# A change to a kernel

A Trainium2 kernel in Tile for eight cores. Each change is traced through the code before it is run; then its result is given, and at the end why.

## The inputs

From the reference program:

~~~python
kernel_name = 'mk_xattn_ffn_d1_seqx_r4_397407'
~~~

The reference program's inputs, by name, type and shape, before any split over the cores:

~~~text
x: bfloat16 [4, 512, 256]
ctx_1024: bfloat16 [4, 512, 256]
mask_BxS2_ff1: bfloat16 [4, 512]
L0_xattn_wq: bfloat16 [256, 256]
L0_xattn_wk: bfloat16 [256, 256]
L0_xattn_wv: bfloat16 [256, 256]
L0_xattn_ln_gamma: bfloat16 [256]
L0_xattn_ln_beta: bfloat16 [256]
L0_xattn_dense_w: bfloat16 [256, 256]
L0_xattn_dense_b: bfloat16 [256]
L0_ffn_gate_w: bfloat16 [8, 256]
L0_ffn_w1: bfloat16 [8, 1024, 256]
L0_ffn_w2: bfloat16 [8, 256, 1024]
~~~

## The kernel

This version passes the check below.

~~~python
import numpy as np
import ml_dtypes
from concourse import mybir, bass
from concourse.libnrt import PhysicalAddress
from concourse.replica_groups import get_dma_mask_from_physical, logical_to_physical_core_id
AF = mybir.ActivationFunctionType
OP = mybir.AluOpType
BF = mybir.dt.bfloat16
F32 = mybir.dt.float32
ALL = [list(range(8))]
AX = mybir.AxisListType
CAP = 96
NU = CAP // 16
TH = CAP
TH0 = 64
TH1 = 80
PIECES = ((0, 1), (1, 3), (4, 2))
GROUPS = ((0, 0, 128, 4), (1, 0, 64, 5), (1, 64, 128, NU))
def input_shard_spec():
    b = ("core_a", "core_b")
    return {
        "ctx_1024": (b, "hbm", None),
        "mask_BxS2_ff1": (b, "hbm"),
    }
def _consts():
    p = np.arange(128)
    blk = (p[:, None] // 16 == p[None, :] // 16).astype(np.float32)
    tri = (p[:, None] < p[None, :]).astype(np.float32)
    iota8 = np.broadcast_to(np.arange(8)[None, :], (128, 8))
    blkq = ((p[:, None] % 32) // 16 == np.arange(32)[None, :] // 16).astype(np.float32)
    iota_ce = np.broadcast_to(np.repeat(np.arange(1, CAP + 1), 8)[None, :], (128, 8 * CAP))
    iota_ce = np.where(iota_ce > TH, -1, iota_ce)
    a, g, m = p // 32, (p // 4) % 8, p % 4
    perm = np.zeros((128, 128))
    perm[p, g * 16 + a * 4 + m] = 1
    sid = 16 * np.arange(NU)[None, :] + p[:, None] // 8 + 1
    return np.concatenate([blkq, iota8, blk, tri, perm, sid, iota_ce], axis=1).astype(ml_dtypes.bfloat16)
NC1 = 32 + 8 + 3 * 128 + NU
def kernel(tc, ins, outs):
    nc = tc.nc
    V, S, G, T, SP = nc.vector, nc.scalar, nc.gpsimd, nc.tensor, nc.sync
    x, ctx, msk = ins["x"], ins["ctx_1024"], ins["mask_BxS2_ff1"]
    wq, wk, wv = ins["L0_xattn_wq"], ins["L0_xattn_wk"], ins["L0_xattn_wv"]
    gam, bet = ins["L0_xattn_ln_gamma"], ins["L0_xattn_ln_beta"]
    dw, db = ins["L0_xattn_dense_w"], ins["L0_xattn_dense_b"]
    gw, w1, w2 = ins["L0_ffn_gate_w"], ins["L0_ffn_w1"], ins["L0_ffn_w2"]
    out = outs[0]
    cd = nc.inline_tensor(_consts(), name="ktable")
    S.preload_act_table_set("natural_log_exp_and_others")
    def rsqrt(out_ap, in_ap, eps, scale=1.0):
        S.activation(out=out_ap, in_=in_ap, func=AF.Ln, scale=scale, bias=eps)
        S.activation(out=out_ap, in_=out_ap, func=AF.Exp, scale=-0.5)
    with (
        tc.sbuf_pool(name="sb", bufs=1) as sb,
        tc.tile_pool(name="wk2", bufs=2) as wp,
        tc.psum_pool(name="ps", bufs=1) as ps,
        tc.manual_schedule(),
    ):
        def tp():
            return ps.tile([128, 1024], BF, name="tp", tag="tp", bufs=2)
        def mm():
            return ps.tile([128, 512], F32, name="mm", tag="mm", bufs=4)
        def sm():
            return ps.tile([128, 512], F32, name="sm", tag="sm", bufs=1)
        cst = sb.tile([128, NC1 + 8 * CAP], BF, name="cst")
        ones = sb.tile([128, 128], BF, name="ones")
        ident_t = sb.tile([128, 128], BF, name="ident")
        fulls = sb.tile([128, 3], BF, name="fulls")
        thr = sb.tile([128, 1], F32, name="thr")
        sid = sb.tile([128, NU], F32, name="sid")
        pa = sb.tile([128, 128], BF, name="pa")
        pb = sb.tile([128, 128], BF, name="pb")
        warm = sb.tile([128, 512], BF, name="warm")
        ctx_s = sb.tile([128, 2, 256], BF, name="ctx_s")
        x_s = sb.tile([128, 2, 256], BF, name="x_s")
        x_r = sb.tile([128, 2, 256], BF, name="x_r")
        wk_s = sb.tile([128, 2, 256], BF, name="wk_s")
        wv_s = sb.tile([128, 2, 256], BF, name="wv_s")
        wq_s = sb.tile([128, 2, 256], BF, name="wq_s")
        dw_s = sb.tile([128, 2, 256], BF, name="dw_s")
        w1_s = sb.tile([128, 8, 256], BF, name="w1_s")
        w2_s = sb.tile([128, 2, 1024], BF, name="w2_s")
        gw_s = sb.tile([8, 256], BF, name="gw_s")
        msk_s = sb.tile([128, 2], BF, name="msk_s")
        gb = sb.tile([128, 2, 256], BF, name="gb")
        db_s = sb.tile([1, 256], BF, name="db_s")
        KVx = sb.tile([128, 4, 2, 128], BF, name="KVx")
        ident = ident_t[:]
        def keep_warm(n):
            p = ps.tile([128, 512], F32, name="wt", tag="wt", bufs=1)
            for _ in range(n):
                T.matmul(p[:], lhsT=warm[:, 0:128], rhs=warm[:], start=True, stop=True)
        pid = SP.partition_id()
        S.dma_start(out=ctx_s[:], in_=ctx[0, :, :].rearrange("(p j) d -> p j d", j=2))
        S.dma_start(out=wk_s[:], in_=wk[:, :].rearrange("(k p) n -> p k n", p=128))
        S.dma_start(out=wv_s[:], in_=wv[:, :].rearrange("(k p) n -> p k n", p=128))
        xv = x[:, :, :].flatten_outer_dims().rearrange("(s k c i) d -> s c k i d", s=2, k=8, c=8)
        for s_ in range(2):
            SP.dma_start(out=x_s[:, s_, :], in_=xv[s_, pid, :, :, :])
        SP.dma_start(out=wq_s[:], in_=wq[:, :].rearrange("(k p) n -> p k n", p=128))
        SP.dma_start(out=dw_s[:], in_=dw[:, :].rearrange("(k p) n -> p k n", p=128))
        SP.dma_start(out=gw_s[:], in_=gw[:, :])
        SP.dma_start(out=db_s[:], in_=db[:].unsqueeze(0))
        SP.dma_start(out=x_r[:], in_=x[:, :, :].flatten_outer_dims().rearrange("(t p c) d -> c p t d", t=2, c=8)[pid, :, :, :])
        SP.dma_start(out=w1_s[:], in_=w1[pid, :, :].rearrange("(t p) d -> p t d", p=128))
        SP.dma_start(out=w2_s[:], in_=w2[pid, :, :].rearrange("(t p) f -> p t f", p=128))
        V.memset(ones[:], 1.0)
        V.memset(warm[:], 0.0)
        V.memset(fulls[:, 0:1], TH / TH0)
        V.memset(fulls[:, 1:2], TH / TH1)
        V.memset(fulls[0:64, 2:3], TH / TH1)
        V.memset(fulls[64:128, 2:3], 0.0)
        V.memset(thr[0:64], TH1 + 0.5)
        V.memset(thr[64:128], TH + 0.5)
        V.memset(pb[:], -1.0 / 256)
        G.affine_select(out=ident, in_=ones[:], pattern=[[-1, 128]], compare_op=OP.is_equal, fill=0.0, base=0, channel_multiplier=1)
        G.memset(KVx[:], 0.0)
        G.dma_start(out=msk_s[:], in_=msk[0, :].rearrange("(p j) -> p j", j=2))
        G.dma_start(out=gb[:, 0, :], in_=gam[:].partition_broadcast(128))
        G.dma_start(out=gb[:, 1, :], in_=bet[:].partition_broadcast(128))
        G.dma_start(out=cst[:, 0:NC1], in_=cd[:, 0:NC1])
        G.dma_start(out=cst[:, NC1:NC1 + 8 * CAP], in_=cd[:, NC1:NC1 + 8 * CAP])
        V.tensor_tensor(out=pa[:], in0=ident, in1=pb[:], op=OP.add)
        blkq = cst[:, 0:32]
        iota8 = cst[:, 32:40]
        blk = cst[:, 40:168]
        tri = cst[:, 168:296]
        perm = cst[:, 296:424]
        iota_ce = cst[:, NC1:NC1 + 8 * CAP]
        keep_warm(5)
        ctxT = sb.tile([128, 2, 256], BF, name="ctxT")
        for k in range(2):
            p = tp()
            for j in range(2):
                T.transpose(p[:, j * 128:(j + 1) * 128], ctx_s[:, j, k * 128:(k + 1) * 128], ident)
            (V.tensor_copy if k else S.copy)(out=ctxT[:, k, :], in_=p[:, 0:256])
        keep_warm(1)
        em = sb.tile([128, 2], F32, name="em")
        em2 = sb.tile([128, 2], F32, name="em2")
        kp = sb.tile([128, 2, 256], BF, name="kp")
        vv = sb.tile([128, 2, 2, 130], BF, name="vv")
        gq = sb.tile([128, 2, 2, 32], BF, name="gq")
        e2x = sb.tile([128, 2], F32, name="e2x")
        mx_x = sb.tile([128, 2], F32, name="mx_x")
        epx = sb.tile([128, 2], F32, name="epx")
        G.tensor_copy(out=em[:], in_=msk_s[:])
        G.tensor_tensor(out=em2[:], in0=em[:], in1=em[:], op=OP.mult)
        for j in range(2):
            G.tensor_copy(out=vv[:, j, :, 128:129], in_=em[:, j:j + 1].unsqueeze(1).broadcast_to([128, 2, 1]))
            G.tensor_copy(out=vv[:, j, :, 129:130], in_=em2[:, j:j + 1].unsqueeze(1).broadcast_to([128, 2, 1]))
        for q in range(4):
            r = slice(q * 32, (q + 1) * 32)
            G.tensor_tensor(
                out=gq[r, :, :, :].rearrange("p g i n -> p (g i) n"),
                in0=gb[r, :, :].rearrange("p g (i n) -> p (g i) n", i=2)[:, :, q * 32:(q + 1) * 32],
                in1=blkq[r, :].unsqueeze(1).broadcast_to([32, 4, 32]), op=OP.mult)
        G.tensor_copy(out=sid[:], in_=cst[:, 424:424 + NU])
        xb = sb.tile([128, 2, 256], BF, name="xb")
        st = sb.tile([128, 2, 2, 6], F32, name="stk")
        mv = sb.tile([128, 2, 2, 2], F32, name="mvk")
        rr = sb.tile([128, 2, 2], F32, name="rrk")
        nm = sb.tile([128, 2, 2], F32, name="nmk")
        kts = [sb.tile([128, 256], BF, name=f"kt{j}") for j in range(2)]
        def project(w, j):
            p = mm()
            for k in range(2):
                T.matmul(p[:, 0:256], lhsT=ctxT[:, k, j * 128:(j + 1) * 128], rhs=(wk_s, wv_s)[w][:, k, :], start=(k == 0), stop=(k == 1))
            V.bn_stats(out=st[:, w, j, :], in_=p[:, 0:256])
            V.bn_aggr(out=mv[:, w, j, :], in_=st[:, w, j, :])
            return p
        w1T = sb.tile([128, 2, 1024], BF, name="w1T")
        w2T = sb.tile([128, 8, 256], BF, name="w2T")
        def w_transposes(n):
            p = ps.tile([128, 1024], BF, name="wt", tag="mm", bufs=4)
            for t in range(8):
                src = w1_s[:, t, n * 128:(n + 1) * 128] if n < 2 else w2_s[:, t % 2, ((n - 2) * 4 + t // 2) * 128:((n - 2) * 4 + t // 2 + 1) * 128]
                T.transpose(p[:, t * 128:(t + 1) * 128], src, ident)
            return p
        def w_evac(p, n, h, E):
            dst = (w1T[:, n, :] if n < 2 else w2T[:, (n - 2) * 4:(n - 1) * 4, :].rearrange("p t d -> p (t d)"))[:, h * 512:(h + 1) * 512]
            (S.copy if E is S else E.tensor_copy)(out=dst, in_=p[:, h * 512:(h + 1) * 512])
        gpf = sb.tile([128, 2, 2], F32, name="gpf")
        stq = sb.tile([128, 2, 6], F32, name="stq")
        mvq = sb.tile([128, 2, 2], F32, name="mvq")
        rsq = sb.tile([128, 2], F32, name="rsq")
        nmq = sb.tile([128, 2], F32, name="nmq")
        qn = [sb.tile([128, 256], BF, name=f"qn{t}") for t in range(2)]
        rd = sb.tile([128, 2], F32, name="rd")
        dwc = [sb.tile([128, 512], BF, name=f"dwc{k}") for k in range(2)]
        dbc = sb.tile([1, 512], BF, name="dbc")
        gc = sb.tile([8, 256], BF, name="gc")
        rg = sb.tile([8, 1], F32, name="rg")
        rb = sb.tile([1, 1], F32, name="rb")
        gT = sb.tile([128, 2, 8], BF, name="gT")
        junk8 = sb.tile([8, 256], BF, name="junk8")
        xT = sb.tile([128, 2, 256], BF, name="xT")
        wq_c = sb.tile([128, 2, 256], BF, name="wq_c")
        pk = [project(0, j) for j in range(2)]
        px = tp()
        for k in range(2):
            for s_ in range(2):
                T.transpose(px[:, (k * 2 + s_) * 128:(k * 2 + s_ + 1) * 128], x_s[:, s_, k * 128:(k + 1) * 128], ident)
        for s_ in range(2):
            junk = wp.tile([128, 256], BF, name="junk")
            S.activation(out=junk[:], in_=x_s[:, s_, :], func=AF.Square, scale=1e-3 / 16, accum_out=e2x[:, s_:s_ + 1])
        pv = [project(1, j) for j in range(2)]
        rsqrt(rr[:, 0, :], mv[:, 0, :, 1], 1e-6)
        S.copy(out=xT[:].rearrange("p k t -> p (k t)"), in_=px[:, 0:512])
        wqp = ps.tile([128, 512], F32, name="wqp", tag="tp", bufs=2)
        for i in range(2):
            for k in range(2):
                T.matmul(wqp[:, i * 256:(i + 1) * 256], lhsT=(pa if i == k else pb)[:], rhs=wq_s[:, k, :], start=(k == 0), stop=(k == 1))
        V.scalar_tensor_tensor(out=nm[:, 0, :], in0=mv[:, 0, :, 0], scalar=-1.0, in1=rr[:, 0, :], op0=OP.mult, op1=OP.mult)
        S.activation(out=kts[0][:], in_=pk[0][:, 0:256], func=AF.Identity, scale=rr[:, 0, 0:1], bias=nm[:, 0, 0:1])
        V.tensor_scalar(out=kts[1][:], in0=pk[1][:, 0:256], scalar1=rr[:, 0, 1:2], scalar2=nm[:, 0, 1:2], op0=OP.mult, op1=OP.add)
        gps = ps.tile([128, 512], F32, name="gps", tag="wt", bufs=1)
        for s_ in range(2):
            for k in range(2):
                T.matmul(gps[:, 4 + s_:5 + s_], lhsT=xT[:, k, s_ * 128:(s_ + 1) * 128], rhs=pb[:, 0:1], start=(k == 0), stop=(k == 1))
        for g in range(2):
            for i in range(2):
                T.matmul(gps[:, g * 2 + i:g * 2 + i + 1], lhsT=gb[0:1, g, i * 128:(i + 1) * 128], rhs=ones[0:1, 0:1], start=True, stop=True)
        S.activation(out=rr[:, 1, :], in_=mv[:, 1, :, 1], func=AF.Ln, bias=1e-6)
        S.activation(out=mx_x[:], in_=gps[:, 4:6], func=AF.Copy, scale=1e-3)
        S.copy(out=gpf[:, 0, :], in_=gps[:, 0:2])
        S.activation(out=gpf[:, 1, :], in_=gps[:, 2:4], func=AF.Copy, bias=1e-6)
        S.activation(out=rr[:, 1, :], in_=rr[:, 1, :], func=AF.Exp, scale=-0.5)
        G.tensor_tensor(out=mx_x[:], in0=mx_x[:], in1=mx_x[:], op=OP.mult)
        G.tensor_tensor(out=epx[:], in0=e2x[:], in1=mx_x[:], op=OP.subtract)
        G.tensor_scalar(out=epx[:], in0=epx[:], scalar1=0.0, scalar2=1e-11, op0=OP.max, op1=OP.add)
        S.copy(out=wq_c[:].rearrange("p k t -> p (k t)"), in_=wqp[:])
        qps = [sm(), ps.tile([128, 512], F32, name="qps1", tag="tp", bufs=2)]
        for s_ in range(2):
            for k in range(2):
                T.matmul(qps[s_][:, 0:256], lhsT=xT[:, k, s_ * 128:(s_ + 1) * 128], rhs=wq_c[:, k, :], start=(k == 0), stop=(k == 1))
        V.tensor_tensor(out=kts[1][:], in0=kts[1][:], in1=gb[:, 0, :], op=OP.mult)
        V.tensor_tensor(out=kts[0][:], in0=kts[0][:], in1=gb[:, 0, :], op=OP.mult)
        V.tensor_tensor(out=rr[:, 1, :], in0=rr[:, 1, :], in1=em2[:], op=OP.mult)
        V.tensor_tensor(out=kts[0][:], in0=kts[0][:], in1=gb[:, 1, :], op=OP.add)
        V.scalar_tensor_tensor(out=nm[:, 1, :], in0=mv[:, 1, :, 0], scalar=-1.0, in1=rr[:, 1, :], op0=OP.mult, op1=OP.mult)
        V.tensor_tensor(out=kts[1][:], in0=kts[1][:], in1=gb[:, 1, :], op=OP.add)
        for j in range(2):
            V.tensor_scalar(out=kp[:, j, :], in0=kts[j][:], scalar1=0.0, scalar2=1e-6, op0=OP.max, op1=OP.add)
        for j in range(2):
            S.activation(out=vv[:, j, :, 0:128], in_=pv[j][:, 0:256].rearrange("p (i n) -> p i n", i=2), func=AF.Identity, scale=rr[:, 1, j:j + 1], bias=nm[:, 1, j:j + 1])
        for s_ in range(2):
            V.bn_stats(out=stq[:, s_, :], in_=qps[s_][:, 0:256])
        for s_ in range(2):
            V.bn_aggr(out=mvq[:, s_, :], in_=stq[:, s_, :])
        kvp = mm()
        for j in range(2):
            for i in range(2):
                T.matmul(kvp[:, i * 130:(i + 1) * 130], lhsT=kp[:, j, i * 128:(i + 1) * 128], rhs=vv[:, j, i, :], start=(j == 0 and i == 0), stop=(j == 1), skip_group_check=True)
        kvv = kvp[:, 0:260].rearrange("p (i n) -> p i n", i=2)
        kvt = sb.tile([128, 2, 32], F32, name="kvt")
        kvb = sb.tile([128, 2, 34], BF, name="kvb")
        for s_ in range(2):
            S.activation(out=rsq[:, s_:s_ + 1], in_=mvq[:, s_, 1:2], func=AF.Ln, bias=epx[:, s_:s_ + 1])
        S.activation(out=rsq[:], in_=rsq[:], func=AF.Exp, scale=-0.5)
        for q in range(4):
            r = slice(q * 32, (q + 1) * 32)
            V.tensor_tensor(out=kvt[r, :, :], in0=kvv[r, :, q * 32:(q + 1) * 32], in1=gq[r, 0, :, :], op=OP.mult)
        V.scalar_tensor_tensor(out=nmq[:], in0=mvq[:, :, 0], scalar=-1.0, in1=rsq[:], op0=OP.mult, op1=OP.mult)
        V.tensor_copy(out=kvb[:, :, 32:34], in_=kvv[:, :, 128:130])
        for i in range(2):
            V.scalar_tensor_tensor(out=kvb[:, i, 0:32], in0=gq[:, 1, i, :], scalar=kvv[:, i, 129:130], in1=kvt[:, i, :], op0=OP.mult, op1=OP.add)
        V.tensor_scalar(out=qn[1][:], in0=qps[1][:, 0:256], scalar1=rsq[:, 1:2], scalar2=nmq[:, 1:2], op0=OP.mult, op1=OP.add)
        ekv = sb.tile([128, 8, 68], BF, name="ekv")
        with tc.collective(replica_groups=ALL, shared_outs=[ekv[:]], sems=1) as cc:
            cc.remote_dma_broadcast_einops(ekv[:], kvb[:].rearrange("p i n -> p (i n)"), remote_sem=cc.sems[0], repeat="R p f -> S p R f")
            cc.wait_inc(cc.sems[0], 16, acquire=[ekv[:]])
        S.activation(out=qn[0][:], in_=qps[0][:, 0:256], func=AF.Identity, scale=rsq[:, 0:1], bias=nmq[:, 0:1])
        for k in range(2):
            junk = wp.tile([128, 256], BF, name="junk")
            S.activation(out=junk[:], in_=dw_s[:, k, :], func=AF.Copy, scale=1.0 / 256, accum_out=rd[:, k:k + 1])
        S.activation(out=junk8[0:1, :], in_=db_s[:], func=AF.Copy, scale=1.0 / 256, accum_out=rb[:])
        G.tensor_scalar(out=dwc[0][:, 0:256], in0=dw_s[:, 0, :], scalar1=rd[:, 0:1], scalar2=None, op0=OP.subtract)
        wt0 = w_transposes(0)
        w_evac(wt0, 0, 0, V)
        pq = [tp(), tp()]
        for s_ in range(2):
            for i in range(2):
                T.transpose(pq[i][:, s_ * 128:(s_ + 1) * 128], qn[s_][:, i * 128:(i + 1) * 128], ident)
        zq = [sb.tile([128, 16, 4, 4], BF, name=f"zq{i}") for i in range(2)]
        q1 = sb.tile([128, 16, 4, 2, 4], BF, name="q1")
        for i in range(2):
            zo, zi = zq[i][:].rearrange("p a b m -> p b m a"), pq[i][:, 0:256].rearrange("p (b m a) -> p b m a", b=4, m=4)
            if i:
                V.tensor_scalar(out=zo, in0=zi, scalar1=gpf[:, 0, i:i + 1], scalar2=gpf[:, 1, i:i + 1], op0=OP.mult, op1=OP.add)
            else:
                S.activation(out=zo, in_=zi, func=AF.Identity, scale=gpf[:, 0, i:i + 1], bias=gpf[:, 1, i:i + 1])
        wt1 = w_transposes(1)
        ek = ekv[:].rearrange("p (b s) (i n) -> p b s i n", b=4, i=2)
        kss = sb.tile([128, 4, 2], F32, name="kss")
        V.tensor_tensor(out=kss[:], in0=ek[:, :, 0, :, 32], in1=ek[:, :, 1, :, 32], op=OP.add)
        for i in (1, 0):
            V.tensor_scalar(out=q1[:].rearrange("p a b h m -> p h (a b) m")[:, i, :, :], in0=zq[i][:].rearrange("p a b m -> p (a b) m"), scalar1=1e-6, scalar2=None, op0=OP.max)
        every = [sb.tile([r1 - r0, 8, 256], BF, name=f"every{g}") for g, (_, r0, r1, _) in enumerate(GROUPS)]
        qs = sb.tile([128, 16, 32], BF, name="qs")
        denp = [sm(), ps.tile([128, 512], F32, name="den1", tag="tp", bufs=2)]
        nump = mm()
        den = sb.tile([128, 512], F32, name="den")
        att = sb.tile([128, 512], BF, name="att")
        attr = sb.tile([128, 2, 16, 16], BF, name="attr")
        attT = sb.tile([128, 2, 2, 128], BF, name="attT")
        w_evac(wt0, 0, 1, S)
        def spread(h):
            V.tensor_tensor(
                out=qs[:, h * 8:(h + 1) * 8, :].rearrange("p a (g m) -> p a g m", m=4),
                in0=q1[:, h * 8:(h + 1) * 8].rearrange("p a b h m -> p a (b h) m"),
                in1=kss[:].rearrange("p b h -> p (b h)").unsqueeze(1).unsqueeze(3).broadcast_to([128, 8, 8, 4]), op=OP.mult)
        def den_sum(h):
            T.matmul(denp[h][:, 0:256], lhsT=blk, rhs=qs[:, h * 8:(h + 1) * 8, :].rearrange("p a g -> p (a g)"), start=True, stop=True)
        spread(0)
        for q in range(4):
            r = slice(q * 32, (q + 1) * 32)
            (G if q >= 2 else V).tensor_tensor(out=KVx[r, :, :, q * 32:(q + 1) * 32], in0=ek[r, :, 0, :, 0:32], in1=ek[r, :, 1, :, 0:32], op=OP.add)
        spread(1)
        for k in range(2):
            if k:
                G.tensor_scalar(out=dwc[k][:, 0:256], in0=dw_s[:, k, :], scalar1=rd[:, k:k + 1], scalar2=None, op0=OP.subtract)
            G.tensor_tensor(out=dwc[k][:, 256:512], in0=dwc[k][:, 0:256], in1=gb[:, 0, :], op=OP.mult)
        G.tensor_tensor(out=xb[:], in0=x_r[:], in1=gb[:, 1, :].unsqueeze(1).broadcast_to([128, 2, 256]), op=OP.add)
        G.memset(every[0][:], 0.0)
        den_sum(0)
        V.tensor_scalar(out=dbc[:, 0:256], in0=db_s[:], scalar1=rb[:], scalar2=None, op0=OP.subtract)
        w_evac(wt1, 1, 0, V)
        V.tensor_tensor(out=dbc[:, 256:512], in0=dbc[:, 0:256], in1=gb[0:1, 0, :], op=OP.mult)
        nv = nump[:].rearrange("p (a b h m) -> p a b h m", a=16, b=4, h=2)
        for b in range(4):
            for i in range(2):
                T.matmul(nv[:, :, b, i, :], lhsT=KVx[:, b, i, :], rhs=q1[:, :, b, i, :], start=True, stop=True)
        den_sum(1)
        wt2 = w_transposes(2)
        for h in range(2):
            S.activation(out=den[:, h * 256:(h + 1) * 256], in_=denp[h][:, 0:256], func=AF.Ln, bias=1e-6)
            S.activation(out=den[:, h * 256:(h + 1) * 256], in_=den[:, h * 256:(h + 1) * 256], func=AF.Exp, scale=-1.0)
        w_evac(wt1, 1, 1, S)
        wt3 = w_transposes(3)
        ops = [sm(), mm()]
        pt = [tp(), tp()]
        for h in range(2):
            V.tensor_tensor(out=att[:, h * 256:(h + 1) * 256], in0=nump[:, h * 256:(h + 1) * 256], in1=den[:, h * 256:(h + 1) * 256], op=OP.mult)
            V.transpose(out=attr[:, :, h * 8:(h + 1) * 8, :].rearrange("p h a e -> p a h e"), in_=att[:, h * 256:(h + 1) * 256])
        def attT_half(h):
            for j in range(2):
                T.transpose(pt[h][:, j * 128:(j + 1) * 128], attr[:, j, h * 8:(h + 1) * 8, :].rearrange("p a e -> p (a e)"), perm)
            (V.tensor_copy if h else S.copy)(
                out=attT[:, h, :, :].rearrange("p t (x l m) -> p l (t x) m", l=2, m=4),
                in_=pt[h][:, 0:256].rearrange("p (l x m) -> p l x m", l=2, m=4))
        T.matmul(ops[0][:], lhsT=ones[0:1, :], rhs=dbc[:], start=True, stop=False)
        attT_half(0)
        T.matmul(ops[1][:], lhsT=ones[0:1, :], rhs=dbc[:], start=True, stop=False)
        w_evac(wt2, 2, 0, S)
        w_evac(wt2, 2, 1, S)
        S.activation(out=junk8[:], in_=gw_s[:], func=AF.Copy, scale=1.0 / 256, accum_out=rg[:])
        attT_half(1)
        T.matmul(ops[0][:], lhsT=attT[:, 0, 0, :], rhs=dwc[0][:], start=False, stop=False)
        T.matmul(ops[1][:], lhsT=attT[:, 0, 1, :], rhs=dwc[0][:], start=False, stop=False)
        w_evac(wt3, 3, 0, V)
        x2 = sb.tile([128, 2, 256], BF, name="x2")
        x2T = sb.tile([128, 2, 256], BF, name="x2T")
        lp = sm()
        so = sb.tile([128, 2], F32, name="so")
        p2 = [tp(), tp()]
        for t in range(2):
            T.matmul(ops[t][:], lhsT=attT[:, 1, t, :], rhs=dwc[1][:], start=False, stop=True)
        so2 = sb.tile([128, 6], F32, name="so2")
        so3 = sb.tile([128, 2, 2], F32, name="so3")
        junk = wp.tile([128, 256], BF, name="junk")
        S.activation(out=junk[:], in_=ops[0][:, 0:256], func=AF.Square, scale=1.0 / 16, accum_out=so3[:, 0, 1:2])
        V.bn_stats(out=so2[:], in_=ops[1][:, 0:256])
        V.bn_aggr(out=so3[:, 1, :], in_=so2[:])
        V.tensor_scalar(out=gc[:], in0=gw_s[:], scalar1=rg[:], scalar2=None, op0=OP.subtract)
        for t in range(2):
            rsqrt(so[:, t:t + 1], so3[:, t, 1:2], 1e-6)
            V.scalar_tensor_tensor(out=x2[:, t, :], in0=ops[t][:, 256:512], scalar=so[:, t:t + 1], in1=xb[:, t, :], op0=OP.mult, op1=OP.add)
        w_evac(wt3, 3, 1, S)
        keep_warm(5)
        gTp = ps.tile([128, 1024], BF, name="gTp", tag="wt", bufs=1)
        for k in range(2):
            T.transpose(gTp[:, k * 8:(k + 1) * 8], gc[:, k * 128:(k + 1) * 128], ident[0:8, 0:8])
        S.copy(out=gT[:].rearrange("p k e -> p (k e)"), in_=gTp[:, 0:16])
        for t in range(2):
            for k in range(2):
                T.transpose(p2[t][:, k * 128:(k + 1) * 128], x2[:, t, k * 128:(k + 1) * 128], ident)
            S.copy(out=x2T[:, :, t * 128:(t + 1) * 128], in_=p2[t][:, 0:256].rearrange("p (k n) -> p k n", k=2))
        for t in range(2):
            for k in range(2):
                T.matmul(lp[:, t * 8:(t + 1) * 8], lhsT=x2T[:, k, t * 128:(t + 1) * 128], rhs=gT[:, k, :], start=(k == 0), stop=(k == 1))
        xn3 = sb.tile([128, 2, 256], BF, name="xn3")
        rs3 = sb.tile([128, 2], F32, name="rs3")
        st3 = sb.tile([128, 2, 6], F32, name="st3")
        mv3 = sb.tile([128, 2, 2], F32, name="mv3")
        for t in range(2):
            V.bn_stats(out=st3[:, t, :], in_=x2[:, t, :])
        for t in range(2):
            V.bn_aggr(out=mv3[:, t, :], in_=st3[:, t, :])
        rsqrt(rs3[:], mv3[:, :, 1], 1e-5)
        mx = sb.tile([128, 2, 8], F32, name="mx")
        lg = lp[:, 0:16].rearrange("p (t e) -> p t e", t=2)
        ix = sb.tile([128, 2, 8], mybir.dt.uint32, name="ix")
        oh = sb.tile([128, 2, 2, 8], BF, name="oh")
        mask = sb.tile([128, 2, 8], BF, name="mask")
        pm = sb.tile([128, 2, 8], BF, name="pm")
        for t in range(2):
            V.max(out=mx[:, t, :], in_=lg[:, t, :])
        for t in range(2):
            V.max_index(out=ix[:, t, :], in_max=mx[:, t, :], in_values=lg[:, t, :])
        dl = sb.tile([128, 2], F32, name="dl")
        ee = sb.tile([128, 2], F32, name="ee")
        g1 = sb.tile([128, 2, 2], F32, name="g1")
        og = sb.tile([128, 2, 2, 8], BF, name="og")
        pmr = sb.tile([128, 2, 16, 8], BF, name="pmr")
        gtr = sb.tile([128, 2, 16, 8], BF, name="gtr")
        G.tensor_tensor(out=dl[:], in0=mx[:, :, 1], in1=mx[:, :, 0], op=OP.subtract)
        for t in range(2):
            S.activation(out=ee[:, t:t + 1], in_=dl[:, t:t + 1], func=AF.Exp, scale=rs3[:, t:t + 1])
        V.tensor_tensor(
            out=oh[:], in0=iota8.unsqueeze(1).unsqueeze(1).broadcast_to([128, 2, 2, 8]),
            in1=ix[:, :, 0:2].unsqueeze(3).broadcast_to([128, 2, 2, 8]), op=OP.is_equal)
        V.tensor_tensor(out=mask[:], in0=oh[:, :, 0, :], in1=oh[:, :, 1, :], op=OP.add)
        G.tensor_scalar(out=g1[:, :, 0], in0=ee[:], scalar1=1.0, scalar2=None, op0=OP.add)
        for t in range(2):
            V.tensor_scalar(out=xn3[:, t, :], in0=x2[:, t, :], scalar1=mv3[:, t, 0:1], scalar2=rs3[:, t:t + 1], op0=OP.subtract, op1=OP.mult)
        keep_warm(4)
        pp = sm()
        for n, (lhsT, t) in enumerate(((tri, 0), (ones[:], 0), (tri, 1))):
            o = 8 * (n > 0)
            for r in range(2):
                T.matmul(pp[:, o:o + 8], lhsT=lhsT, rhs=oh[:, t, r, :], start=(n < 2 and r == 0), stop=(n != 1 and r == 1))
        V.scalar_tensor_tensor(out=pm[:].rearrange("p t e -> p (t e)"), in0=pp[:, 0:16], scalar=1.0, in1=mask[:].rearrange("p t e -> p (t e)"), op0=OP.add, op1=OP.mult)
        S.copy(out=pmr[:], in_=pm[:].unsqueeze(2).broadcast_to([128, 2, 16, 8]))
        cpp = ps.tile([128, 512], F32, name="cpp", tag="tp", bufs=2)
        for o, c, t, first, last in ((0, ones[:, 0:1], 0, True, False), (0, ones[:, 0:1], 1, False, True), (8, fulls[:, 0:1], 0, True, True),
                                     (16, fulls[:, 1:2], 0, True, False), (16, fulls[:, 2:3], 1, False, True)):
            T.matmul(cpp[0:1, o:o + 8], lhsT=c, rhs=mask[:, t, :], start=first, stop=last)
        keep_warm(3)
        sel = sb.tile([128, 2, 8 * CAP], BF, name="sel")
        def select(n):
            c0, c1 = PIECES[n][0] * 128, (PIECES[n][0] + PIECES[n][1]) * 128
            for t in range(2):
                if t or n < 2:
                    V.tensor_tensor(
                        out=sel[:, t, c0:c1].rearrange("p (c e) -> p c e", e=8), in0=iota_ce[:, c0:c1].rearrange("p (c e) -> p c e", e=8),
                        in1=pm[:, t, :].unsqueeze(1).broadcast_to([128, (c1 - c0) // 8, 8]), op=OP.is_equal)
        cmx = sb.tile([1, 8], F32, name="cmx")
        cmi = sb.tile([1, 1], mybir.dt.int32, name="cmi")
        xs = [sb.tile([128, 8, 2, 16 * w], BF, name=f"xs{n}") for n, (_, w) in enumerate(PIECES)]
        xr = [sb.tile([128, 8, 2, 16 * w], BF, name=f"xr{n}") for n, (_, w) in enumerate(PIECES)]
        with tc.collective(replica_groups=ALL, shared_outs=[r[:] for r in xr], sems=3) as cc:
            select(0)
            select(1)
            V.reciprocal(out=g1[:, :, 0], in_=g1[:, :, 0])
            G.tensor_tensor(out=g1[:, :, 1], in0=ee[:], in1=g1[:, :, 0], op=OP.mult)
            G.tensor_tensor(
                out=og[:].rearrange("p t s e -> p (t s) e"), in0=oh[:].rearrange("p t s e -> p (t s) e"),
                in1=g1[:].rearrange("p t s -> p (t s)").unsqueeze(2).broadcast_to([128, 4, 8]), op=OP.mult)
            G.tensor_tensor(
                out=gtr[:], in0=og[:, :, 0, :].unsqueeze(2).broadcast_to([128, 2, 16, 8]),
                in1=og[:, :, 1, :].unsqueeze(2).broadcast_to([128, 2, 16, 8]), op=OP.add)
            for n, (u, w) in enumerate(PIECES):
                if n == 1:
                    select(2)
                if n == 2:
                    V.max(out=cmx[:], in_=cpp[0:1, 0:24])
                    V.tensor_copy(out=cmi[:], in_=cmx[:, 0:1])
                for k in range(2):
                    p = mm()
                    for t in (0, 1) if n < 2 else (1,):
                        T.matmul(p[:, 0:128 * w], lhsT=xn3[:, t, k * 128:(k + 1) * 128], rhs=sel[:, t, u * 128:(u + w) * 128], start=(t == 0 or n == 2), stop=(t == 1))
                    (V.tensor_copy if k else S.copy)(out=xs[n][:, :, k, :], in_=p[:, 0:128 * w].rearrange("p (c e) -> p e c", e=8))
                cc.remote_dma_broadcast_einops(
                    xr[n][:].rearrange("p r k c -> p r (k c)"), xs[n][:].rearrange("p r k c -> p r (k c)"),
                    remote_sem=cc.sems[n], rearrange="R p S f -> S p R f")
                cc.wait_inc(cc.sems[n], 16, acquire=[xr[n][:]])
        most = nc.values_load(cmi[:], min_val=0, max_val=256)
        tb = ps.tile([128, 512], F32, name="tb", tag="wt", bufs=1)
        for o, src in ((0, pmr), (256, gtr)):
            for t in range(2):
                T.matmul(tb[:, o + t * 128:o + (t + 1) * 128], lhsT=src[:, t, :, :].rearrange("p c e -> p (c e)"), rhs=ident, start=True, stop=True)
        tbs = sb.tile([128, 512], BF, name="tbs")
        S.copy(out=tbs[:], in_=tb[:])
        cT = sb.tile([128, 2, NU, 128], BF, name="cT")
        def weigh(t, u):
            V.scalar_tensor_tensor(
                out=cT[:, t, u, :], in0=tbs[:, t * 128:(t + 1) * 128], scalar=sid[:, u:u + 1],
                in1=tbs[:, 256 + t * 128:256 + (t + 1) * 128], op0=OP.is_equal, op1=OP.mult)
        for g in (1, 2):
            G.memset(every[g][:], 0.0)
        ys = sb.tile([128, NU, 256], BF, name="ys")
        yr = sb.tile([128, NU, 256], BF, name="yr")
        fin = [sb.tile([r1 - r0, 256], BF, name=f"fin{g}") for g, (_, r0, r1, _) in enumerate(GROUPS)]
        def overflow():
            go = sb.tile([128, 2, 8], F32, name="go")
            xoT = sb.tile([128, 2, 256], BF, name="xoT")
            V.tensor_scalar(out=go[:, 0, :], in0=pm[:, 0, :], scalar1=TH0 + 0.5, scalar2=None, op0=OP.is_gt)
            V.tensor_scalar(out=go[:, 1, :], in0=pm[:, 1, :], scalar1=thr[:], scalar2=None, op0=OP.is_gt)
            V.tensor_tensor(out=go[:], in0=go[:], in1=gtr[:, :, 0, :], op=OP.mult)
            acc = sb.tile([128, 2, 256], F32, name="acc")
            V.tensor_copy(out=acc[:], in_=x2[:])
            for t in range(2):
                p = tp()
                for k in range(2):
                    T.transpose(p[:, k * 128:(k + 1) * 128], xn3[:, t, k * 128:(k + 1) * 128], ident)
                V.tensor_copy(out=xoT[:, :, t * 128:(t + 1) * 128], in_=p[:, 0:256].rearrange("p (k n) -> p k n", k=2))
            with tc.For_i(0, 8) as e:
                u1 = wp.tile([128, 8, 256], BF, name="u1")
                u2 = wp.tile([128, 2, 1024], BF, name="u2")
                u1T = wp.tile([128, 2, 1024], BF, name="u1T")
                u2T = wp.tile([128, 8, 256], BF, name="u2T")
                ho = wp.tile([128, 8, 256], BF, name="ho")
                SP.dma_start(out=u1[:], in_=w1[e, :, :].rearrange("(t p) d -> p t d", p=128))
                S.dma_start(out=u2[:], in_=w2[e, :, :].rearrange("(t p) f -> p t f", p=128))
                for n in range(4):
                    p = tp()
                    for t in range(8):
                        src = u1[:, t, n * 128:(n + 1) * 128] if n < 2 else u2[:, t % 2, ((n - 2) * 4 + t // 2) * 128:((n - 2) * 4 + t // 2 + 1) * 128]
                        T.transpose(p[:, t * 128:(t + 1) * 128], src, ident)
                    (V.tensor_copy if n % 2 else S.copy)(out=u1T[:, n, :] if n < 2 else u2T[:, (n - 2) * 4:(n - 1) * 4, :].rearrange("p t d -> p (t d)"), in_=p[:])
                for t in range(8):
                    p = mm()
                    for k in range(2):
                        T.matmul(p[:, 0:256], lhsT=u1T[:, k, t * 128:(t + 1) * 128], rhs=xoT[:, k, :], start=(k == 0), stop=(k == 1))
                    S.activation(out=ho[:, t, :], in_=p[:, 0:256], func=AF.Relu)
                for s_ in range(2):
                    p = mm()
                    for t in range(8):
                        T.matmul(p[:, 0:256], lhsT=ho[:, t, s_ * 128:(s_ + 1) * 128], rhs=u2T[:, t, :], start=(t == 0), stop=(t == 7))
                    V.scalar_tensor_tensor(out=acc[:, s_, :], in0=p[:, 0:256], scalar=go[:, s_, bass.ds(e, 1)], in1=acc[:, s_, :], op0=OP.mult, op1=OP.add)
            V.tensor_copy(out=x2[:], in_=acc[:])
        with tc.collective(replica_groups=ALL, shared_outs=[yr[:]] + [e[:] for e in every], sems=8) as cc:
            def ret(n, u0, u1):
                cc.remote_dma_broadcast_einops(
                    yr[:, u0:u1, :].rearrange("p u d -> p (u d)"), ys[:, u0:u1, :].rearrange("p u d -> p (u d)"),
                    remote_sem=cc.sems[n], rearrange="R (S c) f -> S (c R) f", sizes={"c": 16})
                cc.wait_inc(cc.sems[n], 16, acquire=[yr[:, u0:u1, :]])
            hT = [sb.tile([128, 8, w, 128], BF, name=f"hT{n}") for n, (_, w) in enumerate(PIECES)]
            def layer1(n):
                w = PIECES[n][1]
                for t in range(8):
                    p = mm()
                    for k in range(2):
                        T.matmul(
                            p[:, 0:128 * w].rearrange("p (u r c) -> p u r c", r=8, c=16), lhsT=w1T[:, k, t * 128:(t + 1) * 128],
                            rhs=xr[n][:, :, k, :].rearrange("p r (u c) -> p u r c", c=16), start=(k == 0), stop=(k == 1))
                    dst = hT[n][:, t, :, :].rearrange("p u c -> p (u c)")
                    if t % 2 == 0:
                        S.activation(out=dst, in_=p[:, 0:128 * w], func=AF.Relu)
                    else:
                        V.tensor_scalar(out=dst, in0=p[:, 0:128 * w], scalar1=0.0, scalar2=None, op0=OP.max)
            def layer2(u, E):
                p = mm()
                n = max(n for n, (u0, _) in enumerate(PIECES) if u0 <= u)
                for t in range(8):
                    T.matmul(p[:, 0:256], lhsT=hT[n][:, t, u - PIECES[n][0], :], rhs=w2T[:, t, :], start=(t == 0), stop=(t == 7))
                (S.copy if E is S else E.tensor_copy)(out=ys[:, u, :], in_=p[:, 0:256])
            layer1(0)
            layer1(1)
            with tc.If(most > TH):
                overflow()
            for u in range(4):
                weigh(0, u)
            fp = [sm(), ps.tile([128, 512], F32, name="fp1", tag="tp", bufs=2), ps.tile([128, 512], F32, name="fp2", tag="tp", bufs=2)]
            ov = out[:, :, :].flatten_outer_dims().rearrange("(t p c) d -> t p c d", t=2, c=8)
            def combine(g, u0, u1):
                t, r0, r1, nu = GROUPS[g]
                if u0 == 0 and t:
                    T.matmul(fp[g][0:r1 - r0, 0:256], lhsT=ident[:, r0:r1], rhs=x2[:, t, :], start=True, stop=False)
                for u in range(u0, u1):
                    T.matmul(fp[g][0:r1 - r0, 0:256], lhsT=cT[:, t, u, r0:r1], rhs=yr[:, u, :], start=(u == 0 and t == 0), stop=(u == nu - 1))
            def deliver(n, g):
                for arm in tc.SwitchCoreId([mybir.EngineType.Pool]):
                    me = arm.logical % 8
                    chip = [logical_to_physical_core_id(arm.logical - me + k, arm.node_id_4) for k in range(8)]
                    masks = [get_dma_mask_from_physical(k, chip[0]) for k in chip]
                    to = PhysicalAddress.from_phys(chip[0], node_id=arm.node_id_4)
                    cc.remote_dma(
                        every[g][:, me, :], fin[g][:], remote_sem=cc.sems[n], local_sem=cc.sems[7],
                        pid=to.pnc, routing_id=to.rid, dma_engine_mask=masks[me])
                    if me == 0:
                        cc.wait_inc(cc.sems[n], sum(bin(k).count("1") for k in masks), acquire=[every[g][:]])
                    if g == 2:
                        cc.wait_inc(cc.sems[7], 3 * bin(masks[me]).count("1"), acquire_for_writing=[f[:] for f in fin], block_collective=True)
            layer2(0, V)
            for u in range(3):
                weigh(1, u)
            layer2(1, S)
            ret(0, 0, 2)
            layer2(2, V)
            for u in range(3, 6):
                weigh(1, u)
            layer2(3, S)
            ret(1, 2, 4)
            layer1(2)
            combine(0, 0, 4)
            V.tensor_tensor(out=fin[0][:], in0=fp[0][:, 0:256], in1=x2[:, 0, :], op=OP.add)
            deliver(4, 0)
            layer2(4, V)
            ret(2, 4, 5)
            SP.dma_start(out=ov[0, 0:64], in_=every[0][0:64, :, :])
            SP.dma_start(out=ov[0, 64:128], in_=every[0][64:128, :, :])
            layer2(5, S)
            ret(3, 5, 6)
            combine(1, 0, 5)
            V.tensor_copy(out=fin[1][:], in_=fp[1][0:64, 0:256])
            combine(2, 0, 5)
            deliver(5, 1)
            SP.dma_start(out=ov[1, 0:64], in_=every[1][:])
            combine(2, 5, 6)
            S.copy(out=fin[2][:], in_=fp[2][0:64, 0:256])
            deliver(6, 2)
            SP.dma_start(out=ov[1, 64:128], in_=every[2][:])
~~~

## The check

Each version is built for the chip and then run in the instruction-level simulator with its race detector on. The run must end, and the outputs must be finite and agree with the reference within bounds. A version can fail by a data race, a semaphore race, a deadlock, NaN or inf, wrong values, a read of memory that it has not written, or a refusal by the build. The simulator fills memory that was never written with NaN and refuses most reads of bytes that still belong to an earlier tile. Tile gives a tile its slot at its first write; tiles of one tag take their slots in the order in which the code first writes them, while other ready work may be reordered; a deadlock over slots is found when the kernel is built.

## Change 1, to the kernel above

~~~diff
--- before.py
+++ after.py
@@ -170,9 +170,10 @@
             return p
         w1T = sb.tile([128, 2, 1024], BF, name="w1T")
         w2T = sb.tile([128, 8, 256], BF, name="w2T")
-        def w_transposes(n):
-            p = ps.tile([128, 1024], BF, name="wt", tag="mm", bufs=4)
-            for t in range(8):
+        def w_transposes(n, p=None, t0=0, t1=8):
+            if p is None:
+                p = ps.tile([128, 1024], BF, name="wt", tag="mm", bufs=4)
+            for t in range(t0, t1):
                 src = w1_s[:, t, n * 128:(n + 1) * 128] if n < 2 else w2_s[:, t % 2, ((n - 2) * 4 + t // 2) * 128:((n - 2) * 4 + t // 2 + 1) * 128]
                 T.transpose(p[:, t * 128:(t + 1) * 128], src, ident)
             return p
@@ -273,7 +274,6 @@
         for k in range(2):
             junk = wp.tile([128, 256], BF, name="junk")
             S.activation(out=junk[:], in_=dw_s[:, k, :], func=AF.Copy, scale=1.0 / 256, accum_out=rd[:, k:k + 1])
-        S.activation(out=junk8[0:1, :], in_=db_s[:], func=AF.Copy, scale=1.0 / 256, accum_out=rb[:])
         G.tensor_scalar(out=dwc[0][:, 0:256], in0=dw_s[:, 0, :], scalar1=rd[:, 0:1], scalar2=None, op0=OP.subtract)
         wt0 = w_transposes(0)
         w_evac(wt0, 0, 0, V)
@@ -290,12 +290,14 @@
             else:
                 S.activation(out=zo, in_=zi, func=AF.Identity, scale=gpf[:, 0, i:i + 1], bias=gpf[:, 1, i:i + 1])
         wt1 = w_transposes(1)
+        wt2 = w_transposes(2, None, 0, 4)
         ek = ekv[:].rearrange("p (b s) (i n) -> p b s i n", b=4, i=2)
         kss = sb.tile([128, 4, 2], F32, name="kss")
         V.tensor_tensor(out=kss[:], in0=ek[:, :, 0, :, 32], in1=ek[:, :, 1, :, 32], op=OP.add)
         for i in (1, 0):
             V.tensor_scalar(out=q1[:].rearrange("p a b h m -> p h (a b) m")[:, i, :, :], in0=zq[i][:].rearrange("p a b m -> p (a b) m"), scalar1=1e-6, scalar2=None, op0=OP.max)
-        every = [sb.tile([r1 - r0, 8, 256], BF, name=f"every{g}") for g, (_, r0, r1, _) in enumerate(GROUPS)]
+        ev = [sb.tile([128, 8, 256], BF, name=f"ev{t}") for t in range(2)]
+        every = [ev[t][r0:r1, :, :] for t, r0, r1, _ in GROUPS]
         qs = sb.tile([128, 16, 32], BF, name="qs")
         denp = [sm(), ps.tile([128, 512], F32, name="den1", tag="tp", bufs=2)]
         nump = mm()
@@ -304,6 +306,7 @@
         attr = sb.tile([128, 2, 16, 16], BF, name="attr")
         attT = sb.tile([128, 2, 2, 128], BF, name="attT")
         w_evac(wt0, 0, 1, S)
+        S.activation(out=junk8[0:1, :], in_=db_s[:], func=AF.Copy, scale=1.0 / 256, accum_out=rb[:])
         def spread(h):
             V.tensor_tensor(
                 out=qs[:, h * 8:(h + 1) * 8, :].rearrange("p a (g m) -> p a g m", m=4),
@@ -321,8 +324,10 @@
                 G.tensor_scalar(out=dwc[k][:, 0:256], in0=dw_s[:, k, :], scalar1=rd[:, k:k + 1], scalar2=None, op0=OP.subtract)
             G.tensor_tensor(out=dwc[k][:, 256:512], in0=dwc[k][:, 0:256], in1=gb[:, 0, :], op=OP.mult)
         G.tensor_tensor(out=xb[:], in0=x_r[:], in1=gb[:, 1, :].unsqueeze(1).broadcast_to([128, 2, 256]), op=OP.add)
-        G.memset(every[0][:], 0.0)
+        for t in range(2):
+            G.memset(ev[t][:], 0.0)
         den_sum(0)
+        w_transposes(2, wt2, 4, 8)
         V.tensor_scalar(out=dbc[:, 0:256], in0=db_s[:], scalar1=rb[:], scalar2=None, op0=OP.subtract)
         w_evac(wt1, 1, 0, V)
         V.tensor_tensor(out=dbc[:, 256:512], in0=dbc[:, 0:256], in1=gb[0:1, 0, :], op=OP.mult)
@@ -331,7 +336,6 @@
             for i in range(2):
                 T.matmul(nv[:, :, b, i, :], lhsT=KVx[:, b, i, :], rhs=q1[:, :, b, i, :], start=True, stop=True)
         den_sum(1)
-        wt2 = w_transposes(2)
         for h in range(2):
             S.activation(out=den[:, h * 256:(h + 1) * 256], in_=denp[h][:, 0:256], func=AF.Ln, bias=1e-6)
             S.activation(out=den[:, h * 256:(h + 1) * 256], in_=den[:, h * 256:(h + 1) * 256], func=AF.Exp, scale=-1.0)
@@ -474,11 +478,11 @@
                     xr[n][:].rearrange("p r k c -> p r (k c)"), xs[n][:].rearrange("p r k c -> p r (k c)"),
                     remote_sem=cc.sems[n], rearrange="R p S f -> S p R f")
                 cc.wait_inc(cc.sems[n], 16, acquire=[xr[n][:]])
-        most = nc.values_load(cmi[:], min_val=0, max_val=256)
         tb = ps.tile([128, 512], F32, name="tb", tag="wt", bufs=1)
         for o, src in ((0, pmr), (256, gtr)):
             for t in range(2):
                 T.matmul(tb[:, o + t * 128:o + (t + 1) * 128], lhsT=src[:, t, :, :].rearrange("p c e -> p (c e)"), rhs=ident, start=True, stop=True)
+        most = nc.values_load(cmi[:], min_val=0, max_val=256)
         tbs = sb.tile([128, 512], BF, name="tbs")
         S.copy(out=tbs[:], in_=tb[:])
         cT = sb.tile([128, 2, NU, 128], BF, name="cT")
@@ -486,8 +490,6 @@
             V.scalar_tensor_tensor(
                 out=cT[:, t, u, :], in0=tbs[:, t * 128:(t + 1) * 128], scalar=sid[:, u:u + 1],
                 in1=tbs[:, 256 + t * 128:256 + (t + 1) * 128], op0=OP.is_equal, op1=OP.mult)
-        for g in (1, 2):
-            G.memset(every[g][:], 0.0)
         ys = sb.tile([128, NU, 256], BF, name="ys")
         yr = sb.tile([128, NU, 256], BF, name="yr")
         fin = [sb.tile([r1 - r0, 256], BF, name=f"fin{g}") for g, (_, r0, r1, _) in enumerate(GROUPS)]
@@ -529,7 +531,7 @@
                         T.matmul(p[:, 0:256], lhsT=ho[:, t, s_ * 128:(s_ + 1) * 128], rhs=u2T[:, t, :], start=(t == 0), stop=(t == 7))
                     V.scalar_tensor_tensor(out=acc[:, s_, :], in0=p[:, 0:256], scalar=go[:, s_, bass.ds(e, 1)], in1=acc[:, s_, :], op0=OP.mult, op1=OP.add)
             V.tensor_copy(out=x2[:], in_=acc[:])
-        with tc.collective(replica_groups=ALL, shared_outs=[yr[:]] + [e[:] for e in every], sems=8) as cc:
+        with tc.collective(replica_groups=ALL, shared_outs=[yr[:]] + [e[:] for e in ev], sems=8) as cc:
             def ret(n, u0, u1):
                 cc.remote_dma_broadcast_einops(
                     yr[:, u0:u1, :].rearrange("p u d -> p (u d)"), ys[:, u0:u1, :].rearrange("p u d -> p (u d)"),
@@ -556,9 +558,9 @@
                     T.matmul(p[:, 0:256], lhsT=hT[n][:, t, u - PIECES[n][0], :], rhs=w2T[:, t, :], start=(t == 0), stop=(t == 7))
                 (S.copy if E is S else E.tensor_copy)(out=ys[:, u, :], in_=p[:, 0:256])
             layer1(0)
-            layer1(1)
             with tc.If(most > TH):
                 overflow()
+            layer1(1)
             for u in range(4):
                 weigh(0, u)
             fp = [sm(), ps.tile([128, 512], F32, name="fp1", tag="tp", bufs=2), ps.tile([128, 512], F32, name="fp2", tag="tp", bufs=2)]
@@ -576,10 +578,10 @@
                     masks = [get_dma_mask_from_physical(k, chip[0]) for k in chip]
                     to = PhysicalAddress.from_phys(chip[0], node_id=arm.node_id_4)
                     cc.remote_dma(
-                        every[g][:, me, :], fin[g][:], remote_sem=cc.sems[n], local_sem=cc.sems[7],
+                        ev[GROUPS[g][0]][GROUPS[g][1]:GROUPS[g][2], me, :], fin[g][:], remote_sem=cc.sems[n], local_sem=cc.sems[7],
                         pid=to.pnc, routing_id=to.rid, dma_engine_mask=masks[me])
                     if me == 0:
-                        cc.wait_inc(cc.sems[n], sum(bin(k).count("1") for k in masks), acquire=[every[g][:]])
+                        cc.wait_inc(cc.sems[n], sum(bin(k).count("1") for k in masks), acquire=[every[g]])
                     if g == 2:
                         cc.wait_inc(cc.sems[7], 3 * bin(masks[me]).count("1"), acquire_for_writing=[f[:] for f in fin], block_collective=True)
             layer2(0, V)
@@ -598,16 +600,16 @@
             deliver(4, 0)
             layer2(4, V)
             ret(2, 4, 5)
-            SP.dma_start(out=ov[0, 0:64], in_=every[0][0:64, :, :])
-            SP.dma_start(out=ov[0, 64:128], in_=every[0][64:128, :, :])
+            SP.dma_start(out=ov[0, 0:64], in_=ev[0][0:64, :, :])
+            SP.dma_start(out=ov[0, 64:128], in_=ev[0][64:128, :, :])
             layer2(5, S)
             ret(3, 5, 6)
             combine(1, 0, 5)
             V.tensor_copy(out=fin[1][:], in_=fp[1][0:64, 0:256])
             combine(2, 0, 5)
             deliver(5, 1)
-            SP.dma_start(out=ov[1, 0:64], in_=every[1][:])
+            SP.dma_start(out=ov[1, 0:64], in_=every[1])
             combine(2, 5, 6)
             S.copy(out=fin[2][:], in_=fp[2][0:64, 0:256])
             deliver(6, 2)
-            SP.dma_start(out=ov[1, 64:128], in_=every[2][:])
+            SP.dma_start(out=ov[1, 64:128], in_=every[2])
~~~

### Trace

1. Hunks in the diff's order.
 - `w_transposes` gains `p`, `t0`, `t1`; it touches tag `mm` (bufs=4).
 - The ScalarE sum of `db_s` into `rb` moves below `w_evac(wt0, 0, 1, S)`.
 - `wt2` is first written after `wt1`, transposes 0 to 3; transposes 4 to 7 come after `den_sum(0)`; the old call after `den_sum(1)` goes.
 - `every[0..2]`, three tiles, become views of two tiles `ev[0]`, `ev[1]`.
 - The memsets of groups 1 and 2 move up, as part of `ev`.
 - `values_load` moves below the four `tb` matmuls.
 - `shared_outs`, `acquire`, the `remote_dma` target and four output DMAs use the new names.
 - `layer1(1)` moves below the `If`.

2. Slots of tag `mm`. First writes now run pk0, pk1, pv0, pv1, kvp, wt0, wt1, wt2, nump, wt3, ops[1]. Taking slots in turn, on the assumption that they also come free in that order: pk0 A, pk1 B, pv0 C, pv1 D, kvp A, wt0 B, wt1 C, wt2 D, nump A, wt3 B, ops[1] C. Does any first write on TensorE wait for a reader that itself waits on later TensorE work?
 - wt2 on D needs pv1 released. Its last reader is the `vv[:, j, :, 0:128]` activation with j=1, which stands before the `kvp` matmuls. It is satisfied.
 - nump on A needs kvp released. The last readers are the VectorE lines into `kvb`, before the collective that fills `ekv`, and nump's operand `KVx` comes from `ekv` anyway.
 - wt3 on B needs `w_evac(wt0, 0, 1, S)`. ScalarE reaches it before the `den` activations, and it needs only wt0's transposes and the earlier `w_evac(wt0, 0, 0, V)`.
 - ops[1] on C needs `w_evac(wt1, 1, 0, V)` and `w_evac(wt1, 1, 1, S)`. The second follows the `den` activations, which need `den_sum(0)` and `den_sum(1)`; both precede ops[1] on TensorE.
 No cycle closes. On that assumption the next four `mm` tiles, in the dispatch loop, take slots freed by both wt2 evacuations on ScalarE, the `att` products, wt3's evacuations and the VectorE line into `x2[:, t, :]` that reads `ops[1]`. All of these stand before the loop.

3. The split of wt2 in one bank. [128, 1024] bf16 is 2048 bytes, one PSUM bank. First part t=0..3 writes columns 0 to 511, second t=4..7 writes 512 to 1023; together they cover the tile once. The Trainium skill says a 2-byte transpose overwrites and clears the bank's written-bits but not its data, so the first half's data survives the later transposes, and nothing accumulates there. Between the parts only `den_sum(0)` runs on TensorE, in the `sm` bank. Readers `w_evac(wt2, 2, 0, S)` and `(2, 1)` come after both parts, with h=0 and h=1 reading exactly those halves. No reader sits between the two parts, so no ScalarE access meets a transpose in that bank. The sources are `w2_s`, filled by the last of the early SP loads; TensorE may stall on it, which costs time only.

4. `rb`. Writer: `accum_out=rb[:]` on ScalarE, now after `w_evac(wt0, 0, 1, S)`. Reader: `V.tensor_scalar(out=dbc[:, 0:256] ... scalar1=rb[:])`, still later in the code, after `den_sum(0)`. Could VectorE hold up ScalarE here? The ScalarE line needs only `db_s`, and the evacuation before it needs wt0's transposes and, for the same bank, VectorE's `w_evac(wt0, 0, 0, V)`, which stands earlier. `junk8` is next written whole by the `gw_s` activation, on the same engine and later. The read follows its write.

5. The `ev` tiles. Each is 8·256·2 = 4096 bytes per partition. Formerly three tiles of 4096 bytes stood there, since fewer partitions still reserve the bytes, so space shrinks by 4 KiB. Views: group 0 is ev[0][0:128], group 1 ev[1][0:64], group 2 ev[1][64:128]. They are disjoint and cover both tiles.
 Who writes the bytes first? `G.memset(ev[t][:], 0.0)` for t=0 and 1, all 128 partitions. Every core's output DMAs therefore read zeros or delivered rows, never unwritten memory. Uses left under the name `every` are `every[g]` in `acquire`, `every[1]` and `every[2]`: views, with no leftover `[:]` needed.

6. Could a remote write arrive before a core's memset? Both `ev` tiles are in `shared_outs` of the last collective, and the memsets now stand much earlier in the code than that collective, before the dispatch collective too. The removed memsets stood between the two collectives. The distance grows.

7. Deliveries. `fin[2]` is [64, 256] on partitions 0 to 63; the target `ev[1][64:128, me, :]` is [64, 256]. A DMA moves between partitions freely, dim 0 steps one row, and the innermost run is 512 bytes. For me=0, 3 and 7 the byte offset in the row is 0, 1536 and 3584, inside 4096. The semaphores stay 4, 5 and 6 per group with 7 local, and the counts from `masks` are unchanged, including `3 * bin(masks[me])` for the three sends.
 Sharing one tile raises a question: can group 2's arrival meet the read of group 1? The read `in_=every[1]` covers partitions 0 to 63 and waits through sems[5]; the arrivals on sems[6] land in 64 to 127. The bytes are disjoint. If the tracker treated them as overlapping, the result on core 0 would be an extra order, the sems[6] acquire after that SP read, and the SP read does not wait on sems[6]; no loop results. Acquiring part of a shared output while other parts are still to arrive also happens with `yr[:, u0:u1, :]`, though there along the free dimension. How the builder treats a partition slice in `acquire` is not printed.

8. `values_load`. The register load needs `cmi`, written by VectorE in the n=2 trip. The four `tb` matmuls ahead of it need `pmr` (ScalarE), `gtr` (GpSimd) and the `wt` slot, freed after `S.copy(out=gT...)`. None waits on `most`. Its first use is `tc.If(most > TH)`, later. It closes.

9. `layer1(1)` after the `If`. It reads `xr[1]`, acquired in the previous collective, and `w1T`; `overflow()` writes neither, only `x2` and its own tiles. It writes `hT[1]`, first read by `layer2(1, S)` (u=1), still below. Its eight `mm` tiles follow the branch's, whose tiles are all evacuated within the branch. Before the branch, `layer1(0)`'s last four tiles are evacuated by ScalarE and VectorE with no dependence on the branch. `xoT` comes from `xn3`, untouched by the move.

10. GpSimd queue. The longer memsets stand after `xb` and before `dl`; `dl` needs `mx`, far later. The added time delays nothing that a peer needs in order to proceed.

11. Weighing. The `mm` order, the split bank, `rb`, `most` and the moved layer each close on printed lines. The riskiest new access is the delivery into `ev[1][64:128]` while `ev[1][0:64]` is read out; it closes on the disjoint rows of `GROUPS` and separate semaphores 5 and 6, with only the builder's handling of a partition slice unseen. The forecast is a pass.

Verdict before the run: it passes the check (chance of passing: 87 in 100).

### Result

The version passed the check.

## Why change 1 passed

A near version failed with a data race:

~~~text
concourse.bass_interp.WorkerRaceCondition: Worker process crashed during simulation: 1 (exit code 1)
Worker 1 raised bass_rust.RaceCondition: Multi-core race on every1_372: prior op issued by core 0, current op issued by core 0 (detected on core 0)
WRITE(every1_372) without proper synchronization with prior op WRITE(every1_372) which is core 0 Pool instruction #40, but this WRITE is only synchronized with core 0 Pool instructions through #39.
Prior Instruction I-789 :  PL Memset wait:S[DMAHOSTGEN2_88]>=32 out=[dt.bfloat16@every1_372_set:[[2048, 64], [1, 2048]]] mode=Const constant=0  update:S[Pool_88]++1 layer=timed_kernel
[cut]
~~~

From that version to this one (the hunks that bear on the fault; 5 others are left out):

~~~diff
--- before.py
+++ after.py
@@ -324,5 +325,6 @@
             G.tensor_tensor(out=dwc[k][:, 256:512], in0=dwc[k][:, 0:256], in1=gb[:, 0, :], op=OP.mult)
         G.tensor_tensor(out=xb[:], in0=x_r[:], in1=gb[:, 1, :].unsqueeze(1).broadcast_to([128, 2, 256]), op=OP.add)
-        G.memset(every[0][:], 0.0)
+        for t in range(2):
+            G.memset(ev[t][:], 0.0)
         den_sum(0)
         w_transposes(2, wt2, 4, 8)
@@ -559,6 +561,4 @@
             with tc.If(most > TH):
                 overflow()
-            for g in (1, 2):
-                G.memset(every[g][:], 0.0)
             layer1(1)
             for u in range(4):
~~~

The riskiest place is the zeroing of the buffers into which peers and core 0 deliver. Here `G.memset(ev[t][:], 0.0)` stands after the `xb` add, before both the dispatch collective and the last one, whose `shared_outs` hold the `ev` tiles.

The near version zeroed groups 1 and 2 with `G.memset(every[g][:], 0.0)` after `overflow()`, inside the open collective. Its message names that memset (I-789, Pool instruction #40, 64 rows of 2048 elements) as the prior write to `every1`. A later core 0 write is ordered only through Pool #39. That later write is not named; it is likely core 0's own `cc.remote_dma` in `deliver(5, 1)`.

The deciding rule comes from the message: a delivery must be ordered after the memset's completion, and standing later in the code does not give that. That opening the collective supplies the order for earlier writes is inferred from the two results; the handshake is not printed. The kernel before the change was protected likewise: its memsets of groups 1 and 2 stood before the `with`. The Trainium skill says a DMA engine waits on no semaphore; the issuing sequencer waits. A chip run is not run.

The trace in hindsight. Step 6 decided it: the memsets stand before the collective that lists both `ev` tiles. Its close, "The distance grows", is weak, since distance orders nothing; what matters is that the memsets of these `shared_outs` buffers stand before the `with`, since the near version's memsets, inside it, raced.

Step 8 is false in "the `wt` slot, freed after `S.copy(out=gT...)`": `keep_warm(4)` and `keep_warm(3)` take that single slot after `gTp`, so `tb` follows the `keep_warm(3)` tile. The conclusion stands.

Step 10's "delays nothing that a peer needs" is a guess, since how peers learn that a buffer is ready is not printed. Step 7 left the partition slice in `acquire=` open; the pass settles that for the checker. Its "an extra order, the sems[6] acquire after that SP read" would not protect the read: that `cc.wait_inc` executes nothing, so it cannot hold a peer's arrival behind a read. Only the disjoint rows keep the arrival and the read apart. Step 11 ranked the delivery into `ev[1][64:128]` first, while the near failure shows the memset's place was riskier.

To carry over. When a local initialising write to a `shared_outs` buffer moves, check that it still stands before the collective that receives into that buffer opens, or that something orders its completion before the delivery.
